# A change to a kernel

A Trainium2 kernel in raw Bass. Each change is traced through the code before it is run; then its result is given, and at the end why.

## The inputs

From the reference program:

~~~python
kernel_name = 'mk_gnn_preln_d1_gnn_r8_573406'
_drawn_inputs = setup_inputs
def setup_inputs(seed: int=0):
    np.random.seed(seed)
    _w = jnp.asarray
    def _rec_inputs():
        import jax
        import jax.numpy as jnp
        _gk = jax.random.key(seed)
        x = -0.000202 + 1 * jax.random.normal(jax.random.fold_in(_gk, 1), (6250, 128), jnp.float32)
        src = jax.random.randint(jax.random.fold_in(_gk, 2), (200000,), 0, 6250, jnp.int32)
        dst = jnp.minimum((6250 * jax.random.uniform(jax.random.fold_in(_gk, 3), (200000,)) ** 2.0).astype(jnp.int32), 49999)
        _o = jnp.argsort(dst, stable=True)
        src = src[_o]
        dst = dst[_o]
        edge_attr_128 = -5.16925e-05 + 1.00005 * jax.random.normal(jax.random.fold_in(_gk, 12), (200000, 128), jnp.float32)
        return (x, src, dst, edge_attr_128)
    x, src, dst, edge_attr_128 = _rec_inputs()
    def _L0_gnn_setup():
        import jax, jax.numpy as jnp
        import numpy as np
        C = 128
        N_NODES = 6250
        N_EDGES = 100000
        BN_EPS = 1e-05
        def batchnorm(h, w, b):
            mu = jnp.mean(h, axis=0)
            var = jnp.mean((h - mu) ** 2, axis=0)
            return (h - mu) * jax.lax.rsqrt(var + BN_EPS) * w + b
        key = jax.random.key(seed)
        ks = jax.random.split(key, 10)
        lim1 = 1.0 / np.sqrt(2 * C)
        lim2 = 1.0 / np.sqrt(2 * C)
        return {'x': jax.random.normal(ks[0], (N_NODES, C), dtype=jnp.float32), 'edge_index': jax.random.randint(ks[1], (2, N_EDGES), 0, N_NODES), 'edge_attr': jax.random.normal(ks[2], (N_EDGES, C), dtype=jnp.float32), 'u': jax.random.normal(ks[3], (256, C), dtype=jnp.float32), 'batch': jax.random.randint(ks[4], (N_NODES,), 0, 256), 'w1': jax.random.uniform(ks[5], (C, 2 * C), jnp.float32, -lim1, lim1), 'b1': jax.random.uniform(ks[6], (C,), jnp.float32, -lim1, lim1), 'bn1_w': jnp.ones((C,), jnp.float32), 'bn1_b': jnp.zeros((C,), jnp.float32), 'w2': jax.random.uniform(ks[7], (C, 2 * C), jnp.float32, -lim2, lim2), 'b2': jax.random.uniform(ks[8], (C,), jnp.float32, -lim2, lim2), 'bn2_w': jnp.ones((C,), jnp.float32), 'bn2_b': jnp.zeros((C,), jnp.float32)}
    _L0_gnn_all = _L0_gnn_setup()
    _L0_gnn_in = {k: v for k, v in _L0_gnn_all.items() if k in ('u', 'w1', 'b1', 'bn1_w', 'bn1_b', 'w2', 'b2', 'bn2_w', 'bn2_b')}
    del _L0_gnn_all
    return {'x': x, 'src': src, 'dst': dst, 'edge_attr_128': edge_attr_128, 'L0_gnn_u': _L0_gnn_in['u'], 'L0_gnn_w1': _L0_gnn_in['w1'], 'L0_gnn_b1': _L0_gnn_in['b1'], 'L0_gnn_bn1_w': _L0_gnn_in['bn1_w'], 'L0_gnn_bn1_b': _L0_gnn_in['bn1_b'], 'L0_gnn_w2': _L0_gnn_in['w2'], 'L0_gnn_b2': _L0_gnn_in['b2'], 'L0_gnn_bn2_w': _L0_gnn_in['bn2_w'], 'L0_gnn_bn2_b': _L0_gnn_in['bn2_b']}
def setup_inputs(seed=0):
    import zlib
    import numpy as np
    out = dict(_drawn_inputs(seed))
    spreads = {'L0_gnn_bn1_w': (1.0, 0.586),
     'L0_gnn_bn1_b': (0.0, 0.8),
     'L0_gnn_bn2_w': (1.0, 0.2),
     'L0_gnn_bn2_b': (0.0, 0.1)}
    factors = {'L0_gnn_b1': 8.0, 'L0_gnn_b2': 8.0}
    for name, (base, spread) in spreads.items():
        noise = np.random.default_rng([zlib.crc32(name.encode()), seed]).standard_normal(out[name].shape)
        drawn = base * np.exp(spread * noise) if base else spread * noise
        out[name] = jnp.asarray(drawn.astype(out[name].dtype))
    for name, factor in factors.items():
        out[name] = (out[name] * factor).astype(out[name].dtype)
    return out
~~~

## The kernel

This version passes the check below. Parts that the changes do not touch are left out, as marked.

~~~python
from contextlib import ExitStack
import concourse.bass as bass
from concourse import mybir
F32 = mybir.dt.float32
BF16 = mybir.dt.bfloat16
I32 = mybir.dt.int32
U32 = mybir.dt.uint32
ALU = mybir.AluOpType
ACT = mybir.ActivationFunctionType
AX_X = mybir.AxisListType.X
ds = bass.ds
P = 128
K = 4
GE = P * K
U = 12
H = 3
CU = U // H
EB = 6
NPS = 3
PU = U // 2
WIN = 48
HALF = 64
BANK = 512
LN_EPS = 1e-5
BN_EPS = 1e-5
LT = 7
def wait(eng, sem, value):
    if isinstance(value, int) and value <= 0:
        return
    eng.wait_ge(sem, value)
def norm(it, s, unroll):
    return it + s // unroll, s % unroll
def exists(it):
    return not (isinstance(it, int) and it < 0)
def gnn_kernel(nc, x, src, dst, edge_attr, w1, b1, bn1_w, bn1_b, w2, b2, bn2_w, bn2_b, out):
    N, C = x.shape
    E = edge_attr.shape[0]
    assert C == P
    NT = -(-N // P)
    NP = NT * P
    N_LAST = N - (NT - 1) * P
    LTURNS = NT // LT
    assert LTURNS * LT == NT
    FULL = E // GE
    TURNS = FULL // U
    SHORT = FULL - TURNS * U
    assert TURNS >= 3 and SHORT == EB and FULL % H == 0
    TAIL_ROWS = (E - FULL * GE) // K
    assert 0 < TAIL_ROWS < P and FULL * GE + TAIL_ROWS * K == E
    GROUPS = FULL + 1
    BLK = -(-GROUPS // P)
    B_ROWS = FULL - (BLK - 1) * P
    TAIL_E = TAIL_ROWS * K
    TAIL = (TURNS, SHORT)
    CHUNKS = FULL // H
    SWIN = BANK
    NWIN = -(-N // SWIN)
    TABLE = max(NWIN * SWIN, N + WIN)
    PARTS = TURNS - 1
    COLS = -(-N // PARTS)
    assert PARTS <= P and PARTS * COLS <= TABLE and 2 * COLS <= GROUPS * K
    CH = BANK
    CHF = N // CH
# ... lines 64 to 66 left out
    CH_TAIL = N - CHF * CH
    assert CH_TAIL <= P
    p_dram = nc.dram_tensor("p_table", [NP, C], F32, kind="Internal").ap()
    z_dram = nc.dram_tensor("z_edges", [CHUNKS + 1, P, H * GE], F32, kind="Internal").ap()
    cnt_dram = nc.dram_tensor("counts", [PARTS * COLS], F32, kind="Internal").ap()
    inv_dram = nc.dram_tensor("inverse_counts", [PARTS * COLS], F32, kind="Internal").ap()
    base_dram = nc.dram_tensor("base_row_dram", [BLK * P], I32, kind="Internal").ap()
    with ExitStack() as ctx:
        def sb(name, shape, dt=F32):
            return ctx.enter_context(nc.sbuf_tensor(name, shape, dt))
        def sem(name):
            return ctx.enter_context(nc.semaphore(name))
        ps = ctx.enter_context(nc.psum_tensor("ps", [P, 8, BANK], F32))
# ... lines 80 to 84 left out
        iota = sb("iota", [P, SWIN])
# ... lines 86 to 99 left out
        IB = BLK * GE
# ... lines 101 to 120 left out
        hot_bf = sb("hot_bf", [P, NPS, K, WIN], BF16)
        one_hot = sb("one_hot", [P, NPS, 2, K, HALF])
        win_rows = sb("win_rows", [P, 2, C])
        stats = sb("stats", [P, GROUPS, 6])
        src_space = src_idx[:, :, :].rearrange("p g k -> p (g k)").bitcast(F32)
# ... lines 126 to 178 left out
        e_turned = sem("e_turned")
        eT_ready = sem("eT_ready")
        z_ready = sem("z_ready")
        z_counted = sem("z_counted")
        z_saved = sem("z_saved")
        bn_step = sem("bn_step")
        bn_root = sem("bn_root")
        bn1_ready = sem("bn1_ready")
        cnt_hot = sem("cnt_hot")
        cnt_ready = sem("cnt_ready")
        cnt_added = sem("cnt_added")
        counts_cleared = sem("counts_cleared")
        z_in = [sem(f"z_in{c}") for c in range(CU)]
        lin_ready = sem("lin_ready")
        lin_turned = sem("lin_turned")
        exp_ready = sem("exp_ready")
        elu_ready = sem("elu_ready")
        hot_cleared = sem("hot_cleared")
        hot_ready = sem("hot_ready")
        win_ready = sem("win_ready")
        rows_copied = sem("rows_copied")
        win_turned = sem("win_turned")
        win_added = sem("win_added")
        slow_in = sem("slow_in")
        slow_exp = sem("slow_exp")
        slow_lin = sem("slow_lin")
        slow_elu = sem("slow_elu")
        slow_turned = sem("slow_turned")
        slow_edges = sem("slow_edges")
        slow_dst = sem("slow_dst")
        slow_hot = sem("slow_hot")
        slow_win = sem("slow_win")
        slow_added = sem("slow_added")
        cnt_out = sem("cnt_out")
        cnt_in = sem("cnt_in")
        cnt_step = sem("cnt_step")
        inv_out = sem("inv_out")
# ... lines 216 to 218 left out
        y_ready = sem("y_ready")
        y_kept = sem("y_kept")
        y_counted = sem("y_counted")
        bn2_ready = sem("bn2_ready")
        yexp_ready = sem("yexp_ready")
        ylin_ready = sem("ylin_ready")
        yelu_ready = sem("yelu_ready")
        yelu_turned = sem("yelu_turned")
        res_ready = sem("res_ready")
        res_out = [sem(f"res_out{s}") for s in range(U3)]
        e_full = edge_attr[0:FULL * GE, :].rearrange("(g p k) c -> p g (k c)", p=P, k=K)
        e_tail = edge_attr[FULL * GE:E, :].rearrange("(p k) c -> p (k c)", k=K)
        out_full = out[0:CHF * CH, :].rearrange("(n t p) c -> p n t c", p=P, t=CH // P)
        def count(it, s):
            return it * U + s
        edge_bank = [ps[:, b, :] for b in range(NPS)]
        z_bank = [ps[:, NPS + b, :] for b in range(NPS)]
        win_bank = [ps[:, 6 + b, :] for b in range(2)]
        y_bank = [ps[:, b, :] for b in range(U3)]
        turn_bank = [ps[:, U3 + b, :] for b in range(U3)]
        def uses(it, s, depth):
            return it * (U // depth) + s // depth
        def edge_turns(eng, turn):
            turn(0, U)
            with eng.Fori(1, TURNS) as it:
                turn(it, U)
            turn(TURNS, SHORT)
        def node_turns(eng, turn, first=0, last=LTURNS):
            turn(first)
            with eng.Fori(first + 1, last) as it:
                turn(it)
        def load_indices(eng, raw_idx, ids, landed):
            b0 = (BLK - 1) * P * GE
            eng.dma_start(raw_idx[:, 0:BLK - 1, :], ids[0:b0].rearrange("(j g e) -> g j e", g=P, e=GE)).then_inc(landed, 16)
            eng.dma_start(raw_idx[0:B_ROWS, BLK - 1, :], ids[b0:FULL * GE].rearrange("(g e) -> g e", e=GE)).then_inc(landed, 16)
            eng.dma_start(raw_idx[B_ROWS:B_ROWS + 1, BLK - 1, 0:TAIL_E],
                          ids[FULL * GE:E].rearrange("(g e) -> g e", g=1)).then_inc(landed, 16)
            eng.dma_start(raw_idx[B_ROWS:B_ROWS + 1, BLK - 1, TAIL_E:GE],
                          ids[FULL * GE:FULL * GE + GE - TAIL_E].rearrange("(g e) -> g e", g=1)).then_inc(landed, 16)
        def node_chunks(eng, step):
            for s in range(U3):
                step(0, s, CH)
            with eng.Fori(1, TURNS3) as it:
                for s in range(U3):
                    step(it, s, CH)
            step(TURNS3, 0, CH_TAIL)
        block = ctx.enter_context(nc.Block())
        @block.sync
        def _(sp):
            def load_x(t0, t1, landed):
                sp.dma_start(x_sb[:, t0:t1, :], x[t0 * P:t1 * P, :].rearrange("(t p) c -> p t c", p=P)).then_inc(landed, 16)
# ... lines 270 to 282 left out
            def turn_a(it):
                sp.wait_ge(p_added, it + 1)
                sp.dma_start(p_view[:, ds(it, 1), :, :].rearrange("p n t c -> p (n t) c"),
                             p_st.rearrange("p (t c) -> p t c", c=C)).then_inc(p_out, 16)
# ... lines 287 to 289 left out
            def load_edges(it, c):
                n = count(it, c * H)
                half = c % 2
                wait(sp, e_turned, n - EB + H)
                sp.dma_start(e_buf[:, half * H:(half + 1) * H, :], e_full[:, ds(n, H), :]).then_inc(e_in[half], 16)
            def store_z(it, c):
                half = c % 2
                wait(sp, z_saved, count(it, c * H + H))
                sp.dma_start(z_dram[ds(it * CU + c, 1), :, :].rearrange("n p f -> (n p) f"),
                             z_buf[:, half * H:(half + 1) * H, :].rearrange("p a b -> p (a b)")).then_inc(z_out[half], 16)
            def turn_b(it, groups, base_step=False):
                for c in range(groups // H):
                    load_edges(it, c)
                    if base_step and c == 1:
                        sp.wait_ge(base_ready, 1)
                        sp.dma_start(base_dram.rearrange("(j g) -> g j", g=P), base_i[:, :], allow_slow_non_contiguous=True).then_inc(base_out, 16)
                        sp.wait_ge(base_out, 16)
                        sp.dma_start(base_row[:, :], base_dram.rearrange("(o g) -> o g", o=1)).then_inc(base_in, 16)
                    before, slot = norm(it, c - 2, CU)
                    if exists(before):
                        store_z(before, slot)
            turn_b(0, U, base_step=True)
            with sp.Fori(1, TURNS) as it:
# ... lines 313 to 315 left out
            sp.wait_ge(e_turned, FULL - H)
            sp.dma_start(e_buf[0:TAIL_ROWS, 0, :], e_tail).then_inc(e_in[0], 16)
            for c in range(n_tail - 2, n_tail):
                store_z(TURNS, c)
# ... lines 320 to 324 left out
            def all_z_stored():
                sp.wait_ge(z_out[0], 16 * (CHUNKS // 2 + 1))
                sp.wait_ge(z_out[1], 16 * (CHUNKS // 2))
            def load_z(it, c):
                if isinstance(it, int) and it == 0 and c == 2:
                    all_z_stored()
                    sp.wait_ge(z_counted, GROUPS)
                wait(sp, lin_ready, (it - 1) * PU + -(-(c * H + H) // 2))
                sp.dma_start(zi_buf[:, c * H:(c + 1) * H, :].rearrange("p a b -> p (a b)"),
                             z_dram[ds(it * CU + c, 1), :, :].rearrange("n p f -> (n p) f")).then_inc(z_in[c], 16)
            def invert_counts():
                sp.dma_start(cnt_dram.rearrange("(o n) -> o n", o=1), agg[0:1, 1, 0:PARTS * COLS]).then_inc(cnt_out, 16)
                sp.wait_ge(cnt_out, 16)
                sp.dma_start(cnt_part, cnt_dram.rearrange("(p n) -> p n", p=PARTS)).then_inc(cnt_in, 16)
                sp.wait_ge(cnt_step, 3)
                sp.dma_start(inv_dram.rearrange("(p n) -> p n", p=PARTS), inv_part).then_inc(inv_out, 16)
            def take_inverse(n):
                sp.dma_start(agg[:, 1, ds(n * COLS, COLS)], inv_dram[ds(n * COLS, COLS)].partition_broadcast(P)).then_inc(inv_in, 16)
            def turn_c(it, groups):
                for c in range(groups // H):
                    load_z(it, c)
                    if not isinstance(it, int) and c == 0:
                        sp.wait_ge(inv_out, 16)
                        take_inverse(it - 1)
                if isinstance(it, int) and it == 0:
                    sp.wait_ge(cnt_added, GROUPS + 1)
                    invert_counts()
            sp.wait_ge(flag_ready, 1)
            wide = sp.value_load(flag[0:1, 0:1], min_val=0, max_val=N)
            with sp.If(wide < WIN):
                edge_turns(sp, turn_c)
                sp.wait_ge(lin_ready, (TURNS - 1) * PU + -(-(SHORT + 1) // 2))
                sp.dma_start(zi_buf[:, SHORT, 0:TAIL_E], z_dram[CHUNKS, :, 0:TAIL_E]).then_inc(z_in[SHORT // H], 16)
            with sp.Else():
                all_z_stored()
# ... lines 360 to 371 left out
            def store_res(it, s):
                wait(sp, res_ready, it * U3 + s + 1)
                sp.dma_start(out_full[:, ds(it * U3 + s, 1), :, :].rearrange("p n t c -> p (n t) c"),
                             res_buf[:, s, :].rearrange("p (t c) -> p t c", c=C)).then_inc(res_out[s], 16)
# ... lines 376 to 384 left out
        def _(pool):
# ... lines 386 to 408 left out
            def take_indices(it, c, n):
                for s in range(c * H, c * H + H):
                    wait(pool, g_in[s], 16 * K * it)
                pool.tensor_copy(idx_now[:, c * H:c * H + n, :], src_idx[:, ds(count(it, c * H), n), :]).then_inc(idx_copied, 1)
            def gather(s, rows):
                for k in range(K):
                    pool.indirect_dma_start(
                        out=g_buf[0:rows, s, k * C:(k + 1) * C], out_offset=None,
                        in_=p_dram[:, :],
                        in_offset=bass.IndirectOffsetOnAxis(ap=idx_now[0:rows, s, k:k + 1].bitcast(U32), axis=0),
                    ).then_inc(g_in[s], 16)
            def turn_b(it, groups):
                for c in range(groups // H):
                    pool.wait_ge(idx_copied, it * CU + c + 1)
                    wait(pool, z_ready, count(it - 1, c * H + H))
                    if isinstance(it, int) and it == 0 and c == 1:
                        pool.wait_ge(idx_kept, BLK)
                    if isinstance(it, int) and it == TURNS and c == groups // H - 1:
                        take_indices(TURNS, c + 1, 1)
                    else:
                        take_indices(*norm(it, c + 1, CU), H)
                    for s in range(c * H, c * H + H):
                        gather(s, P)
# ... lines 432 to 435 left out
            pool.wait_ge(idx_copied, CHUNKS + 1)
            pool.wait_ge(z_ready, count(TURNS - 1, SHORT + 1))
            gather(SHORT, TAIL_ROWS)
            pool.wait_ge(bn_step, 1)
# ... lines 440 to 442 left out
            def line(it, q, groups, cols):
                m = it * PU + q
                for c in sorted({2 * q // H, (2 * q + groups - 1) // H}):
                    pool.wait_ge(z_in[c], 16 * (it + 1))
                wait(pool, lin_turned, m - NPS + 1)
            def line_now(it, q, groups, cols):
                f = q % NPS * 2
                pool.tensor_scalar(f_buf[:, f:f + 2, :].rearrange("p a b -> p (a b)")[:, 0:cols],
                                   zi_buf[:, 2 * q:2 * q + 2, :].rearrange("p a b -> p (a b)")[:, 0:cols],
                                   bn_k[:, 1:2], bn_k[:, 4:5], ALU.mult, ALU.add).then_inc(lin_ready, 1)
            def turn_c(it, groups):
                for q in range(groups // 2):
                    after, slot = norm(it, q + 2, PU)
                    following = (after, slot, 2, 2 * GE)
                    if isinstance(it, int) and it == TURNS and slot == SHORT // 2:
                        following = (TURNS, slot, 1, TAIL_E)
                    ends = isinstance(it, int) and it == TURNS and slot > SHORT // 2
                    if not ends:
                        line(*following)
                        line_now(*following)
# ... lines 463 to 477 left out
            def ratio(it, s, cols):
                n = it * U3 + s
                cs = ds(n * CH, cols)
                wait(pool, mean_ready, n - U3 + 1)
                pool.tensor_tensor(ratio_buf[:, s, 0:cols], agg[:, 0, cs], agg[:, 1, cs], ALU.mult).then_inc(ratio_ready, 1)
# ... lines 483 to 488 left out
        def _(pe):
            pe.wait_ge(consts_ready, 6)
            pe.wait_ge(w_in, 32)
            for i, w in enumerate((w1_sb, w2_sb)):
                for j in range(2):
                    last = pe.transpose(ps[:, 6, (2 * i + j) * C:(2 * i + j + 1) * C], w[:, j * C:(j + 1) * C], ident[:, :])
            last.then_inc(w_turned, 1)
            def turn_indices(what, ready, value, first):
                pe.wait_ge(ready, value)
                for n in range(first, first + BLK):
                    if n >= 2:
                        pe.wait_ge(idx_kept, n - 1)
                    for k in range(K):
                        last = pe.transpose(ps[:, 7 - n % 2, k * P:(k + 1) * P], what[:, n - first, k:GE:K], ident[:, :])
                    last.then_inc(idx_turned, 1)
            tr_bank = ps[:, 0:2, :].rearrange("p a b -> p (a b)")
            p_bank = ps[:, 2:4, :].rearrange("p a b -> p (a b)")
            pe.wait_ge(wT_ready, 2)
            def turn_a(it):
                wait(pe, hT_copied, it)
                for t in range(LT):
                    pe.wait_ge(h_ready, it * LT + t + 1)
                    last = pe.transpose(tr_bank[:, t * P:(t + 1) * P], h_st[:, t * P:(t + 1) * P], ident[:, :])
                last.then_inc(h_turned, 1)
                pe.wait_ge(hT_copied, it + 1)
                wait(pe, p_added, it)
                for t in range(LT):
                    last = pe.matmul(p_bank[:, t * P:(t + 1) * P], hT_st[:, t * P:(t + 1) * P], wT[:, 0, :], start=True, stop=True)
                last.then_inc(p_product, 1)
            node_turns(pe, turn_a)
            turn_indices(src_f, idx_float, 1, 0)
# ... lines 520 to 522 left out
            pe.wait_ge(idx_kept, 3 * BLK)
            pe.transpose(ps[0:1, 6, 0:P], dspan1[:, 0:1], ident[:, :]).then_inc(span_turned, 1)
            pe.wait_ge(p_added, LTURNS)
            pe.wait_ge(flag_ready, 1)
            def turn_edges(it, s, rows):
                n = count(it, s)
                if s % H == 0:
                    pe.wait_ge(e_in[s // H % 2], 16 * (uses(it, s, EB) + 1))
                wait(pe, eT_ready, n - NPS + 1)
                for k in range(K):
                    last = pe.transpose(edge_bank[s % NPS][:, k * rows:(k + 1) * rows],
                                        e_buf[0:rows, s % EB, k * C:(k + 1) * C], ident[0:rows, 0:rows])
                last.then_inc(e_turned, 1)
            def product(it, s, rows):
                n = count(it, s)
                bank = z_bank[s % NPS]
                pe.wait_ge(eT_ready, n + 1)
                wait(pe, z_saved, n - NPS + 1)
                pe.matmul(bank[:, 0:K * rows], wT[:, 1, :], t_buf[:, s % NPS, 0:K * rows], start=True, stop=False)
                pe.wait_ge(g_in[s], 16 * K * (it + 1))
                for k in range(K):
                    last = pe.matmul(bank[:, k * rows:(k + 1) * rows], g_buf[0:rows, s, k * C:(k + 1) * C],
                                     ident[0:rows, 0:rows], start=False, stop=(k == K - 1))
                last.then_inc(z_ready, 1)
            def window_counts(it, s, rows):
                n = count(it, s)
                pe.wait_ge(cnt_hot, n + 1)
                wait(pe, cnt_added, n)
                for k in range(K):
                    last = pe.matmul(win_bank[s % 2][:, 0:WIN], ones_bf[0:rows, :], hot_bf[0:rows, s % NPS, k, :],
                                     start=(k == 0), stop=(k == K - 1))
                last.then_inc(cnt_ready, 1)
            def turn_b(it, groups):
                for s in range(groups):
                    if isinstance(it, int) and it == TURNS and s == groups - 1:
                        turn_edges(*TAIL, TAIL_ROWS)
                    else:
                        turn_edges(*norm(it, s + 1, U), P)
                    window_counts(it, s, P)
                    product(it, s, P)
            turn_edges(0, 0, P)
            edge_turns(pe, turn_b)
            window_counts(*TAIL, TAIL_ROWS)
            product(*TAIL, TAIL_ROWS)
            pe.wait_ge(z_saved, GROUPS)
            pe.wait_ge(cnt_added, GROUPS + 1)
            pair_bank = [ps[:, 2 * b:2 * b + 2, :] for b in range(2)]
            def turn_lines(it, q, groups, rows):
                m = it * PU + q
                f = q % NPS * 2
                pe.wait_ge(lin_ready, m + 1)
                wait(pe, elu_ready, m - 2 + 1)
                for g in range(groups):
                    for k in range(K):
                        last = pe.transpose(pair_bank[q % 2][0:rows, g, k * C:(k + 1) * C],
                                            f_buf[:, f + g, k * rows:(k + 1) * rows], ident[:, :])
                last.then_inc(lin_turned, 1)
            def windows(it, q, groups, rows):
                m = it * PU + q
                pe.wait_ge(elu_ready, m + 1)
                pe.wait_ge(hot_ready, m + 1)
                wait(pe, rows_copied, m - 2 + 1)
                for k in range(K):
                    for g in range(groups):
                        last = pe.matmul(ps[g * HALF:(g + 1) * HALF, 4 + q % 2, 0:C], one_hot[0:rows, q % NPS, g, k, :],
                                         m_buf[0:rows, q % NPS * 2 + g, k * C:(k + 1) * C],
                                         start=(k == 0), stop=(k == K - 1), tile_position=(0, g * HALF))
                last.then_inc(win_ready, 1)
            def turn_windows(it, q, groups):
                m = it * PU + q
                used = groups * HALF
                pe.wait_ge(rows_copied, m + 1)
                wait(pe, win_added, 2 * (m - 1))
                pe.transpose(ps[:, 6 + q % 2, 0:used], win_rows[0:used, q % 2, :], ident[0:used, 0:used]).then_inc(win_turned, 1)
            def turn_c(it, groups):
                for q in range(groups // 2):
                    turn_lines(it, q, 2, P)
                    before, slot = norm(it, q - 1, PU)
                    if exists(before):
                        windows(before, slot, 2, P)
                    before, slot = norm(it, q - 2, PU)
                    if exists(before):
                        turn_windows(before, slot, 2)
            pe.wait_ge(flag_ready, 1)
            wide = pe.value_load(flag[0:1, 0:1], min_val=0, max_val=N)
            with pe.If(wide < WIN):
                edge_turns(pe, turn_c)
                turn_lines(TURNS, SHORT // 2, 1, TAIL_ROWS)
                windows(TURNS, SHORT // 2 - 1, 2, P)
                turn_windows(TURNS, SHORT // 2 - 2, 2)
                windows(TURNS, SHORT // 2, 1, TAIL_ROWS)
                turn_windows(TURNS, SHORT // 2 - 1, 2)
                turn_windows(TURNS, SHORT // 2, 1)
            with pe.Else():
                def slow_group(n, rows):
                    pe.wait_ge(slow_elu, n + 2)
                    for k in range(K):
                        last = pe.transpose(edge_bank[0][0:rows, k * C:(k + 1) * C],
                                            z_buf[:, 0, k * rows:(k + 1) * rows], ident[:, :])
                    last.then_inc(slow_turned, 1)
                    with pe.Fori(0, NWIN) as w:
                        pe.wait_ge(slow_edges, n + 1)
                        step = n * NWIN + w
                        pe.wait_ge(slow_hot, step + 1)
                        pe.wait_ge(slow_added, step + 1)
                        hot = z_buf[0:rows, 2:2 + K, :]
                        for k in range(K):
                            pe.matmul(win_bank[0][:, :], g_buf[0:rows, 0, k * C:(k + 1) * C], hot[:, k, :],
                                      start=(k == 0), stop=(k == K - 1))
                        for k in range(K):
                            last = pe.matmul(win_bank[1][:, :], ones_bf[0:rows, :], hot[:, k, :].bitcast(BF16)[:, 1:2 * SWIN:2],
                                             start=(k == 0), stop=(k == K - 1))
                        last.then_inc(slow_win, 1)
                with pe.Fori(0, FULL) as n:
                    slow_group(n, P)
                slow_group(FULL, TAIL_ROWS)
            def node_product(it, s, cols):
                n = it * U3 + s
                pe.wait_ge(mean_ready, n + 1)
                wait(pe, y_kept, n - U3 + 1)
                cs = ds(n * CH, cols)
                pe.matmul(y_bank[s][:, 0:cols], wT[:, 2, :], hT[:, cs], start=True, stop=False)
                pe.matmul(y_bank[s][:, 0:cols], wT[:, 3, :], t_buf[:, s, 0:cols], start=False, stop=True).then_inc(y_ready, 1)
            def turn_nodes(it, s, cols):
                n = it * U3 + s
                pe.wait_ge(yelu_ready, n + 1)
                wait(pe, res_ready, n - U3 + 1)
                for t in range(-(-cols // P)):
                    rows = min(P, cols - t * P)
                    last = pe.transpose(turn_bank[s][0:rows, t * C:(t + 1) * C], node_buf[:, s, t * P:t * P + rows], ident[:, :])
                last.then_inc(yelu_turned, 1)
            node_chunks(pe, node_product)
            node_chunks(pe, turn_nodes)
        @block.scalar
        def _(act):
# ... lines 658 to 660 left out
            def keep_indices(kept, first):
                for n in range(first, first + BLK):
                    j = n - first
                    act.wait_ge(idx_turned, n + 1)
                    size = min(P, GROUPS - j * P)
                    act.activation(kept[:, j * P:j * P + size, :].rearrange("p g k -> p k g"),
                                   ps[:, 7 - n % 2, :].rearrange("p (k g) -> p k g", k=K)[:, :, 0:size], ACT.Copy).then_inc(idx_kept, 1)
            tr_bank = ps[:, 0:2, :].rearrange("p a b -> p (a b)")
            def rectify(it):
                act.wait_ge(ln_ready, it + 1)
                wait(act, h_turned, it)
                for t in range(LT):
                    act.activation(h_st[:, t * P:(t + 1) * P], x_sb[:, ds(it * LT + t, 1), :].rearrange("p n c -> p (n c)"),
                                   ACT.Relu, bias=ln_bias[:, ds(it * LT + t, 1)], scale=rstd[:, ds(it * LT + t, 1)]).then_inc(h_ready, 1)
            def copy_hT(it):
                act.wait_ge(h_turned, it + 1)
                wait(act, p_product, it)
                wait(act, hT_saved, it)
                act.activation(hT_st, tr_bank[:, 0:LT * P], ACT.Copy).then_inc(hT_copied, 1)
            def turn_a(it):
                rectify(it)
                copy_hT(it)
# ... lines 683 to 686 left out
            def keep_eT(it, s, rows):
                n = count(it, s)
                act.wait_ge(e_turned, n + 1)
                wait(act, z_ready, n - NPS + 1)
                act.activation(t_buf[:, s % NPS, 0:K * rows], edge_bank[s % NPS][:, 0:K * rows], ACT.Copy).then_inc(eT_ready, 1)
            def keep_z(it, s, rows):
                n = count(it, s)
                act.wait_ge(z_ready, n + 1)
                if s % H == 0:
                    wait(act, z_out[s // H % 2], 16 * uses(it, s, EB))
                wait(act, z_counted, n - EB + 1)
                act.activation(z_buf[:, s % EB, 0:K * rows], z_bank[s % NPS][:, 0:K * rows], ACT.Copy).then_inc(z_saved, 1)
            def turn_b(it, groups):
                for s in range(groups):
                    keep_eT(it, s, P)
                    before, slot = norm(it, s - 1, U)
                    if exists(before):
                        keep_z(before, slot, P)
            edge_turns(act, turn_b)
            keep_eT(*TAIL, TAIL_ROWS)
            keep_z(TURNS, SHORT - 1, P)
            keep_z(*TAIL, TAIL_ROWS)
            def exponent(it, q, groups, rows):
                m = it * PU + q
                act.wait_ge(lin_turned, m + 1)
                wait(act, win_ready, m - NPS + 1)
                f = q % NPS * 2
                b = q % 2 * 2
                act.activation(m_buf[0:rows, f:f + groups, :], ps[0:rows, b:b + groups, :], ACT.Exp,
                               bias=minus_one[0:rows, 0:1]).then_inc(exp_ready, 1)
            def copy_rows(it, q, groups):
                m = it * PU + q
                used = groups * HALF
                act.wait_ge(win_ready, m + 1)
                wait(act, win_turned, m - 2 + 1)
                act.activation(win_rows[0:used, q % 2, :], ps[0:used, 4 + q % 2, 0:C], ACT.Copy).then_inc(rows_copied, 1)
            def turn_c(it, groups):
                for q in range(groups // 2):
                    before, slot = norm(it, q - 2, PU)
                    if exists(before):
                        copy_rows(before, slot, 2)
                    exponent(it, q, 2, P)
            act.wait_ge(flag_ready, 1)
            wide = act.value_load(flag[0:1, 0:1], min_val=0, max_val=N)
            act.wait_ge(bn1_ready, 1)
            with act.If(wide < WIN):
                edge_turns(act, turn_c)
                copy_rows(TURNS, SHORT // 2 - 2, 2)
                exponent(TURNS, SHORT // 2, 1, TAIL_ROWS)
                copy_rows(TURNS, SHORT // 2 - 1, 2)
                copy_rows(TURNS, SHORT // 2, 1)
            with act.Else():
                def slow_group(n, rows):
                    act.wait_ge(slow_in, 16 * (n + 1))
                    act.activation(t_buf[:, 0, 0:K * rows], e_buf[:, 0, 0:K * rows], ACT.Exp,
                                   bias=bn_k[:, 3:4], scale=bn_k[:, 1:2]).then_inc(slow_exp, 1)
                    act.wait_ge(slow_turned, n + 2)
                    act.wait_ge(slow_win, n * NWIN + 1)
                    act.activation(g_buf[0:rows, 0, :], edge_bank[0][0:rows, :], ACT.Copy).then_inc(slow_edges, 1)
                with act.Fori(0, FULL) as n:
                    slow_group(n, P)
                slow_group(FULL, TAIL_ROWS)
            def keep_y(it, s, cols):
                n = it * U3 + s
                act.wait_ge(y_ready, n + 1)
                act.activation(hT[:, ds(n * CH, cols)], y_bank[s][:, 0:cols], ACT.Identity, bias=vecs[:, 2:3]).then_inc(y_kept, 1)
            def node_exponent(it, s, cols):
                n = it * U3 + s
                wait(act, yelu_turned, n - U3 + 1)
                act.activation(t_buf[:, s, 0:cols], hT[:, ds(n * CH, cols)], ACT.Exp,
                               bias=bn2_k[:, 3:4], scale=bn2_k[:, 1:2]).then_inc(yexp_ready, 1)
                act.activation(node_buf[:, s, 0:cols], hT[:, ds(n * CH, cols)], ACT.Identity,
                               bias=bn2_k[:, 4:5], scale=bn2_k[:, 1:2]).then_inc(ylin_ready, 1)
# ... lines 760 to 763 left out
        def _(dve):
            p_bank = ps[:, 2:4, :].rearrange("p a b -> p (a b)")
            def layer_statistics(it):
                for t in range(it * LT, it * LT + LT):
                    dve.bn_stats(ln_st[:, t, :], x_sb[:, t, :])
                dve.drain()
                for t in range(it * LT, it * LT + LT):
                    dve.bn_aggr(ln_mv[:, t, :], ln_st[:, t, :]).then_inc(ln_step, 1)
            def node_table(it):
                dve.wait_ge(hT_copied, it + 1)
                dve.tensor_copy(hT[:, ds(it * LT * P, LT * P)], hT_st).then_inc(hT_saved, 1)
                dve.wait_ge(p_product, it + 1)
                wait(dve, p_out, 16 * it)
                dve.tensor_tensor(p_st.rearrange("p (t c) -> p t c", c=C), p_bank[:, 0:LT * P].rearrange("p (t c) -> p t c", c=C),
                                  b1_rows[:, :].unsqueeze(1).to_broadcast([P, LT, C]), ALU.add).then_inc(p_added, 1)
            dve.wait_ge(x_first, 16)
            layer_statistics(0)
            dve.wait_ge(w_turned, 1)
            dve.tensor_copy(wT[:, 0:3, :].rearrange("p a b -> p (a b)"), ps[:, 6, 0:3 * C]).then_inc(wT_ready, 1)
            dve.tensor_scalar(wT[:, 3, :], ps[:, 6, 3 * C:4 * C], -1.0, None, ALU.mult).then_inc(wT_ready, 1)
            AHEAD = 3
            dve.wait_ge(x_second, 16)
# ... lines 786 to 798 left out
            dve.tensor_copy(dst_f, dst_raw).then_inc(idx_float, 1)
            dve.wait_ge(idx_float, 2)
            dve.tensor_reduce(dmin[:, :], dst_f, AX_X, ALU.min).then_inc(dminmax, 1)
            dve.tensor_reduce(dmax[:, :], dst_f, AX_X, ALU.max).then_inc(dminmax, 1)
            dve.wait_ge(dminmax, 2)
            for j in range(BLK):
                dve.tensor_scalar(rel_f[:, j, :], dst_f[:, j, :], dmin[:, j:j + 1], None, ALU.subtract).then_inc(rel_ready, 1)
            dve.tensor_copy(base_i[:, :], dmin[:, :]).then_inc(base_ready, 1)
            dve.tensor_tensor(dspan[:, :], dmax[:, :], dmin[:, :], ALU.subtract).then_inc(span_step, 1)
            dve.wait_ge(span_step, 1)
            dve.tensor_reduce(dspan1[:, :], dspan[:, :], AX_X, ALU.max).then_inc(span_step, 1)
            dve.wait_ge(span_turned, 1)
            dve.tensor_reduce(span_all[:, :], ps[0:1, 6, 0:P], AX_X, ALU.max).then_inc(span_step, 1)
            dve.wait_ge(span_step, 3)
            dve.tensor_copy(flag[:, :], span_all[:, :]).then_inc(flag_ready, 1)
            dve.wait_ge(idx_kept, 3 * BLK)
            dve.memset(agg_flat, 0.0).then_inc(cnt_added, 1)
            dve.memset(one_hot[:, :, :, :, :].rearrange("p n g k w -> p (n g k w)"), 0.0).then_inc(hot_cleared, 1)
            dve.wait_ge(hot_cleared, 1)
            dve.wait_ge(base_in, 16)
            def statistics(it, s, rows):
                n = count(it, s)
                dve.wait_ge(z_saved, n + 1)
                dve.bn_stats(stats[:, ds(n, 1), :].rearrange("p n f -> p (n f)"), z_buf[:, s % EB, 0:K * rows]).then_inc(z_counted, 1)
            def hot(matrix, n, groups, rows):
                return dve.tensor_tensor(
                    matrix,
                    rel_dst[0:rows, ds(n, groups), :].rearrange("p n k -> p (n k)").unsqueeze(2).to_broadcast([rows, groups * K, WIN]),
                    iota[0:rows, 0:WIN].unsqueeze(1).to_broadcast([rows, groups * K, WIN]),
                    ALU.is_equal)
            def count_hot(it, s, rows):
                n = count(it, s)
                wait(dve, cnt_ready, n - NPS + 1)
                hot(hot_bf[0:rows, s % NPS, :, :], n, 1, rows).then_inc(cnt_hot, 1)
            def add_counts(it, s):
                n = count(it, s)
                base = dve.value_load(base_row[0:1, ds(n, 1)], min_val=0, max_val=N - 1)
                dve.wait_ge(cnt_ready, n + 1)
                dve.wait_ge(cnt_added, n + 1)
                table = agg[:, 1, ds(base, WIN)]
                dve.tensor_tensor(table, table, win_bank[s % 2][:, 0:WIN], ALU.add).then_inc(cnt_added, 1)
            def turn_b(it, groups):
                for s in range(groups):
                    count_hot(it, s, P)
                    before, slot = norm(it, s - 1, U)
                    if exists(before):
                        add_counts(before, slot)
                        statistics(before, slot, P)
            edge_turns(dve, turn_b)
            count_hot(*TAIL, TAIL_ROWS)
            add_counts(TURNS, SHORT - 1)
            statistics(TURNS, SHORT - 1, P)
            add_counts(*TAIL)
            statistics(*TAIL, TAIL_ROWS)
            def bn_constants(mv, k, weight, bias, first, root):
                dve.wait_ge(bn_root, root)
                dve.tensor_tensor(k[:, 1:2], k[:, 0:1], weight, ALU.mult).then_inc(bn_step, 1)
                dve.wait_ge(bn_step, first + 1)
                dve.tensor_tensor(k[:, 2:3], mv[:, 0:1], k[:, 1:2], ALU.mult).then_inc(bn_step, 1)
                dve.wait_ge(bn_step, first + 2)
                dve.tensor_tensor(k[:, 3:4], bias, k[:, 2:3], ALU.subtract).then_inc(bn_step, 1)
                dve.wait_ge(bn_step, first + 3)
                dve.tensor_scalar(k[:, 4:5], k[:, 3:4], 1.0, None, ALU.add).then_inc(bn_step, 1)
                dve.wait_ge(bn_step, first + 4)
            dve.wait_ge(z_counted, GROUPS)
            dve.bn_aggr(bn_mv[:, :], stats[:, :, :].rearrange("p n f -> p (n f)")).then_inc(bn_step, 1)
            bn_constants(bn_mv, bn_k, vecs[:, 0:1], vecs[:, 1:2], 1, 2)
            dve.engine_nop().then_inc(bn1_ready, 1)
            def elu(it, q, groups, rows):
                m = it * PU + q
                f = q % NPS * 2
                b = q % 2 * 2
                edges = m_buf[0:rows, f:f + groups, :]
                dve.wait_ge(exp_ready, m + 1)
                dve.scalar_tensor_tensor(out=edges, in0=edges, scalar=1.0, in1=ps[0:rows, b:b + groups, :],
                                         op0=ALU.min, op1=ALU.max).then_inc(elu_ready, 1)
            def sum_hot(it, q, groups, rows):
                m = it * PU + q
                wait(dve, win_ready, m - NPS + 1)
                hot(one_hot[0:rows, q % NPS, 0:groups, :, 0:WIN].rearrange("p g k w -> p (g k) w"),
                    count(it, 2 * q), groups, rows).then_inc(hot_ready, 1)
            def add_window(it, q, g):
                n = count(it, 2 * q + g)
                base = dve.value_load(base_row[0:1, ds(n, 1)], min_val=0, max_val=N - 1)
                dve.wait_ge(win_turned, it * PU + q + 1)
                wait(dve, win_added, n)
                table = agg[:, 0, ds(base, WIN)]
                dve.tensor_tensor(table, table, ps[:, 6 + q % 2, g * HALF:g * HALF + WIN], ALU.add).then_inc(win_added, 1)
            def invert_counts():
                dve.wait_ge(cnt_in, 16)
                dve.tensor_scalar(inv_part, cnt_part, 1.0, None, ALU.max).then_inc(cnt_step, 1)
                dve.wait_ge(cnt_step, 1)
                dve.reciprocal(inv_part, inv_part).then_inc(cnt_step, 1)
                dve.wait_ge(cnt_step, 2)
                dve.scalar_tensor_tensor(out=inv_part, in0=cnt_part, scalar=1.0, in1=inv_part, op0=ALU.min, op1=ALU.mult).then_inc(cnt_step, 1)
            LAG_C = 3
            def turn_c(it, groups):
                for q in range(groups // 2):
                    elu(it, q, 2, P)
                    if isinstance(it, int) and it == 0 and q == 2:
                        invert_counts()
                    before, slot = norm(it, q - LAG_C, PU)
                    if exists(before):
                        add_window(before, slot, 0)
                    if isinstance(it, int) and it == TURNS and q == SHORT // 2 - 1:
                        sum_hot(TURNS, SHORT // 2, 1, TAIL_ROWS)
                    else:
                        sum_hot(*norm(it, q + 1, PU), 2, P)
                    if exists(before):
                        add_window(before, slot, 1)
            wide = dve.value_load(flag[0:1, 0:1], min_val=0, max_val=N)
            with dve.If(wide < WIN):
                sum_hot(0, 0, 2, P)
                edge_turns(dve, turn_c)
                elu(TURNS, SHORT // 2, 1, TAIL_ROWS)
                for q in range(SHORT // 2 - LAG_C, SHORT // 2):
                    for g in range(2):
                        add_window(*norm(TURNS, q, PU), g)
                add_window(TURNS, SHORT // 2, 0)
            with dve.Else():
                for ahead in (slow_elu, slow_turned, slow_win):
                    dve.engine_nop().then_inc(ahead, 1)
                dve.wait_ge(cnt_added, GROUPS + 1)
                dve.memset(agg[:, 1, :], 0.0).then_inc(slow_added, 1)
                dve.wait_ge(slow_added, 1)
                def slow_group(n, rows):
                    line = z_buf[:, 0, 0:K * rows]
                    now = one_hot[:, 0, 0, 0, 0:K]
                    dve.wait_ge(slow_in, 16 * (n + 1))
                    dve.wait_ge(slow_turned, n + 1)
                    dve.tensor_scalar(line, e_buf[:, 0, 0:K * rows], bn_k[:, 1:2], bn_k[:, 4:5], ALU.mult, ALU.add).then_inc(slow_lin, 1)
# ... lines 930 to 934 left out
                    with dve.Fori(0, NWIN) as w:
# ... lines 936 to 938 left out
                        for k in range(K):
                            last = dve.tensor_scalar(z_buf[:, 2 + k, :], iota[:, :], now[:, k:k + 1], None, ALU.is_equal)
                        last.then_inc(slow_hot, 1)
                        dve.wait_ge(slow_hot, step + 1)
                        dve.tensor_scalar(now, now, float(SWIN), None, ALU.subtract).then_inc(slow_dst, 1)
                        dve.wait_ge(slow_win, step + 2)
                        table = agg[:, :, ds(w * SWIN, SWIN)]
                        dve.tensor_tensor(table, table, ps[:, 6:8, :], ALU.add).then_inc(slow_added, 1)
                        dve.wait_ge(slow_added, step + 2)
                with dve.Fori(0, FULL) as n:
                    slow_group(n, P)
                slow_group(FULL, TAIL_ROWS)
                invert_counts()
            def mean(it, s, cols):
                n = it * U3 + s
                dve.wait_ge(ratio_ready, n + 1)
                wait(dve, y_ready, n - U3 + 1)
                dve.scalar_tensor_tensor(out=t_buf[:, s, 0:cols], in0=agg[:, 1, ds(n * CH, cols)], scalar=0.0,
                                         in1=ratio_buf[:, s, 0:cols], op0=ALU.is_gt, op1=ALU.subtract).then_inc(mean_ready, 1)
            def node_statistics(it, s, cols):
                n = it * U3 + s
                dve.wait_ge(y_kept, n + 1)
                dve.bn_stats(stats2[:, ds(n, 1), :].rearrange("p n f -> p (n f)"), hT[:, ds(n * CH, cols)]).then_inc(y_counted, 1)
            def node_elu(it, s, cols):
                n = it * U3 + s
                line = node_buf[:, s, 0:cols]
                dve.wait_ge(ylin_ready, n + 1)
                dve.wait_ge(yexp_ready, n + 1)
                dve.scalar_tensor_tensor(out=line, in0=t_buf[:, s, 0:cols], scalar=1.0, in1=line,
                                         op0=ALU.min, op1=ALU.max).then_inc(yelu_ready, 1)
            def residual(it, s, cols):
                n = it * U3 + s
                tiles = -(-cols // P)
                rows = min(P, cols)
                dve.wait_ge(yelu_turned, n + 1)
                wait(dve, res_out[s], 16 * it)
                dve.scalar_tensor_tensor(out=res_buf[0:rows, s, 0:tiles * C], in0=turn_bank[s][0:rows, 0:tiles * C], scalar=-1.0,
                                         in1=x_sb[0:rows, ds(n * (CH // P), tiles), :].rearrange("p t c -> p (t c)"),
                                         op0=ALU.add, op1=ALU.add).then_inc(res_ready, 1)
            LAG = 2
            for first, second in ((mean, node_statistics), (node_elu, residual)):
                def turn_nodes(it, chunks, cols):
                    for s in range(chunks):
                        first(it, s, cols)
                        before, slot = norm(it, s - LAG, U3)
                        if exists(before):
                            second(before, slot, CH)
                turn_nodes(0, U3, CH)
# ... lines 987 to 996 left out
_INS = ["x", "src", "dst", "edge_attr_128", "L0_gnn_w1", "L0_gnn_b1", "L0_gnn_bn1_w", "L0_gnn_bn1_b",
        "L0_gnn_w2", "L0_gnn_b2", "L0_gnn_bn2_w", "L0_gnn_bn2_b"]
def kernel(**inputs):
# ... lines 1000 to 1005 left out
    for name in _INS:
        a = _np.ascontiguousarray(inputs[name])
        arrays[f"in_{name}"] = a
        args.append(nc.dram_tensor(f"in_{name}", a.shape, _mybir.dt.from_np(a.dtype), kind="ExternalInput").ap())
    shape = inputs["x"].shape
    args.append(nc.dram_tensor("out_0", shape, _mybir.dt.float32, kind="ExternalOutput").ap())
# ... lines 1012 to 1015 left out
~~~

## The check

Each version is built for the chip and then run in the instruction-level simulator with its race detector on. The run must end, and the outputs must be finite and agree with the reference within bounds. A version can fail by a data race, a semaphore race, a deadlock, NaN or inf, wrong values, a read of memory that it has not written, or a refusal by the build. The simulator fills memory that was never written with NaN and refuses most reads of bytes that still belong to an earlier tile. The race detector takes semaphore waits and drains, with what follows from them, as order. Queue order serves between TensorE's matmuls and transposes, except in the row-tile case below; on another engine it does not order a compute instruction's write after an earlier compute instruction's read, whatever the distance. It also counts as data races, when nothing orders them, two engines on one PSUM bank and 32-partition quadrant, reads included; two matmuls from different row tiles of one tiling mode into one bank and quadrant; and two Pool instructions in which different Q7 cores both read or both write the same 16 partitions, the cores being counted from each operand's start partition. A wait on an engine's compute instruction covers its earlier compute instructions. Most reads of SBUF or PSUM bytes last written under another tensor's name are refused, padding included.

## Change 1, to the kernel above

~~~diff
--- before.py
+++ after.py
@@ -194,6 +194,7 @@
         exp_ready = sem("exp_ready")
         elu_ready = sem("elu_ready")
         hot_cleared = sem("hot_cleared")
+        iota_kept = sem("iota_kept")
         hot_ready = sem("hot_ready")
         win_ready = sem("win_ready")
         rows_copied = sem("rows_copied")
@@ -234,6 +235,7 @@
         edge_bank = [ps[:, b, :] for b in range(NPS)]
         z_bank = [ps[:, NPS + b, :] for b in range(NPS)]
         win_bank = [ps[:, 6 + b, :] for b in range(2)]
+        iota_row = ps[:, 5, 0:WIN]
         y_bank = [ps[:, b, :] for b in range(U3)]
         turn_bank = [ps[:, U3 + b, :] for b in range(U3)]
         def uses(it, s, depth):
@@ -581,10 +583,10 @@
                 m = it * PU + q
                 pe.wait_ge(elu_ready, m + 1)
                 pe.wait_ge(hot_ready, m + 1)
-                wait(pe, rows_copied, m - 2 + 1)
+                wait(pe, rows_copied, m)
                 for k in range(K):
                     for g in range(groups):
-                        last = pe.matmul(ps[g * HALF:(g + 1) * HALF, 4 + q % 2, 0:C], one_hot[0:rows, q % NPS, g, k, :],
+                        last = pe.matmul(ps[g * HALF:(g + 1) * HALF, 4, 0:C], one_hot[0:rows, q % NPS, g, k, :],
                                          m_buf[0:rows, q % NPS * 2 + g, k * C:(k + 1) * C],
                                          start=(k == 0), stop=(k == K - 1), tile_position=(0, g * HALF))
                 last.then_inc(win_ready, 1)
@@ -597,10 +599,10 @@
             def turn_c(it, groups):
                 for q in range(groups // 2):
                     turn_lines(it, q, 2, P)
-                    before, slot = norm(it, q - 1, PU)
+                    before, slot = norm(it, q - 2, PU)
                     if exists(before):
                         windows(before, slot, 2, P)
-                    before, slot = norm(it, q - 2, PU)
+                    before, slot = norm(it, q - 3, PU)
                     if exists(before):
                         turn_windows(before, slot, 2)
             pe.wait_ge(flag_ready, 1)
@@ -608,6 +610,8 @@
             with pe.If(wide < WIN):
                 edge_turns(pe, turn_c)
                 turn_lines(TURNS, SHORT // 2, 1, TAIL_ROWS)
+                windows(TURNS, SHORT // 2 - 2, 2, P)
+                turn_windows(TURNS, SHORT // 2 - 3, 2)
                 windows(TURNS, SHORT // 2 - 1, 2, P)
                 turn_windows(TURNS, SHORT // 2 - 2, 2)
                 windows(TURNS, SHORT // 2, 1, TAIL_ROWS)
@@ -719,20 +723,20 @@
                 used = groups * HALF
                 act.wait_ge(win_ready, m + 1)
                 wait(act, win_turned, m - 2 + 1)
-                act.activation(win_rows[0:used, q % 2, :], ps[0:used, 4 + q % 2, 0:C], ACT.Copy).then_inc(rows_copied, 1)
+                act.activation(win_rows[0:used, q % 2, :], ps[0:used, 4, 0:C], ACT.Copy).then_inc(rows_copied, 1)
             def turn_c(it, groups):
                 for q in range(groups // 2):
+                    exponent(it, q, 2, P)
                     before, slot = norm(it, q - 2, PU)
                     if exists(before):
                         copy_rows(before, slot, 2)
-                    exponent(it, q, 2, P)
             act.wait_ge(flag_ready, 1)
             wide = act.value_load(flag[0:1, 0:1], min_val=0, max_val=N)
             act.wait_ge(bn1_ready, 1)
             with act.If(wide < WIN):
                 edge_turns(act, turn_c)
+                exponent(TURNS, SHORT // 2, 1, TAIL_ROWS)
                 copy_rows(TURNS, SHORT // 2 - 2, 2)
-                exponent(TURNS, SHORT // 2, 1, TAIL_ROWS)
                 copy_rows(TURNS, SHORT // 2 - 1, 2)
                 copy_rows(TURNS, SHORT // 2, 1)
             with act.Else():
@@ -820,16 +824,16 @@
                 n = count(it, s)
                 dve.wait_ge(z_saved, n + 1)
                 dve.bn_stats(stats[:, ds(n, 1), :].rearrange("p n f -> p (n f)"), z_buf[:, s % EB, 0:K * rows]).then_inc(z_counted, 1)
-            def hot(matrix, n, groups, rows):
+            def hot(matrix, n, groups, rows, columns):
                 return dve.tensor_tensor(
                     matrix,
                     rel_dst[0:rows, ds(n, groups), :].rearrange("p n k -> p (n k)").unsqueeze(2).to_broadcast([rows, groups * K, WIN]),
-                    iota[0:rows, 0:WIN].unsqueeze(1).to_broadcast([rows, groups * K, WIN]),
+                    columns[0:rows, :].unsqueeze(1).to_broadcast([rows, groups * K, WIN]),
                     ALU.is_equal)
             def count_hot(it, s, rows):
                 n = count(it, s)
                 wait(dve, cnt_ready, n - NPS + 1)
-                hot(hot_bf[0:rows, s % NPS, :, :], n, 1, rows).then_inc(cnt_hot, 1)
+                hot(hot_bf[0:rows, s % NPS, :, :], n, 1, rows, iota[:, 0:WIN]).then_inc(cnt_hot, 1)
             def add_counts(it, s):
                 n = count(it, s)
                 base = dve.value_load(base_row[0:1, ds(n, 1)], min_val=0, max_val=N - 1)
@@ -876,7 +880,7 @@
                 m = it * PU + q
                 wait(dve, win_ready, m - NPS + 1)
                 hot(one_hot[0:rows, q % NPS, 0:groups, :, 0:WIN].rearrange("p g k w -> p (g k) w"),
-                    count(it, 2 * q), groups, rows).then_inc(hot_ready, 1)
+                    count(it, 2 * q), groups, rows, iota_row).then_inc(hot_ready, 1)
             def add_window(it, q, g):
                 n = count(it, 2 * q + g)
                 base = dve.value_load(base_row[0:1, ds(n, 1)], min_val=0, max_val=N - 1)
@@ -908,6 +912,8 @@
                         add_window(before, slot, 1)
             wide = dve.value_load(flag[0:1, 0:1], min_val=0, max_val=N)
             with dve.If(wide < WIN):
+                dve.tensor_copy(iota_row, iota[:, 0:WIN]).then_inc(iota_kept, 1)
+                dve.wait_ge(iota_kept, 1)
                 sum_hot(0, 0, 2, P)
                 edge_turns(dve, turn_c)
                 elu(TURNS, SHORT // 2, 1, TAIL_ROWS)
~~~

### Trace

1. The diff, hunk by hunk.
- `iota_kept`: one new semaphore.
- `iota_row = ps[:, 5, 0:WIN]`: 48 fp32 columns of PSUM bank 5 on 128 partitions.
- `windows` (PE): output moves from bank `4 + q % 2` to bank 4, and the wait becomes `rows_copied >= m`.
- PE `turn_c`: `windows` lags by 2 and `turn_windows` by 3. The tail gains `windows(TURNS, 1)` and `turn_windows(TURNS, 0)`.
- `copy_rows` (ACT) reads bank 4. `exponent` now precedes `copy_rows`, in the loop and in the tail.
- `hot` takes `columns`. `count_hot` passes `iota[:, 0:WIN]` and `sum_hot` passes `iota_row`.
- DVE fast branch: `tensor_copy(iota_row, iota[:, 0:WIN])` and a wait on `iota_kept`.

2. Constants: E = 200000 and GE = 512 give FULL = 390, TURNS = 32, SHORT = 6 and TAIL_ROWS = 80. PU = 6, NPS = 3 and SHORT // 2 = 3. One turn holds pairs q = 0..5; the last holds 0..2 plus the 80-row pair 3, so m runs from 0 to 195. Since PU is divisible by 2 and by 3, `q % 2` equals m % 2 and `q % 3` equals m % 3.

3. Is the new semaphore sound? Only the DVE increments `iota_kept`, once, and only the DVE waits for 1. The printed semaphores number on the order of a hundred against the Trainium skill's 256 per NeuronCore.

4. Is bank 5 free when the copy is issued? `z_bank[2]` is bank 5, written by `product` and read by ACT in `keep_z`. In `statistics(*TAIL)` the DVE has waited `z_saved >= 391`, then `z_counted >= GROUPS`. ACT increments `z_saved` on the reading activation, itself after `z_ready` from PE's last matmul of the group. So every pass-B access to bank 5 precedes the copy.

5. Does anything touch bank 5 while it holds the row? In pass C `pair_bank` covers banks 0..3, `windows` writes 4, `turn_windows` writes 6 and 7. ACT reads 0..3 and 4. The DVE reads 0..3, 5, 6 and 7. No access of PE or ACT remains on bank 5, so neither the values nor the bank rule is disturbed. Pool only touches SBUF there.

6. What of the node phase? U3's definition is left out, but `turn_bank` uses `U3 + b` below 8 banks, so U3 is at most 4 and `y_bank` stays within 0..3. A `turn_bank` may be bank 5. PE writes it after `yelu_ready`, a DVE instruction issued after all `sum_hot` calls. That wait covers the earlier reads.

7. Are the operands legal? The copy writes fp32 to PSUM, which VectorE may do. In `hot`, `rel_dst` lies in SBUF and `iota_row` in PSUM; the PSUM page of the Trainium skill permits one PSUM tensor input per VectorE instruction, and there is exactly one. The tail slices `columns[0:80, :]`, giving [80, 1→4, 48] against output [80, 4, 48]. A full pair gives [128, 8, 48]. All 128 x 48 elements are written under `ps` before the first `sum_hot`, and `dve.wait_ge(iota_kept, 1)` closes the same-engine read after write. The source `iota` was already used by `count_hot`. The values are unconverted fp32, so equality is unchanged.

8. Does one window bank suffice? `windows(m)` waits `rows_copied >= m`. At m = 0 the wait is skipped, and bank 4's earlier user `z_bank[1]` is finished by `pe.wait_ge(z_saved, GROUPS)`. At m = 1 it needs copy 0 done; at m = 100, copies 0..99; at m = 195, copies 0..194. Each copy reads bank 4 and increments on itself. ACT's `win_ready >= m + 1` orders the read after the matmuls. The two groups g write partitions 0..63 and 64..127, separate quadrants, both on row tile 0, so `start` on one does not clear the other's bits.

9. Can the stricter wait close a cycle? For iteration m, the order is:
- PE: turn_lines(m) [lin_ready m+1, elu_ready m-1], windows(m-2) [elu_ready m-1, hot_ready m-1, rows_copied m-2], turn_windows(m-3) [rows_copied m-2, win_added 2(m-4)].
- ACT: exponent(m) [lin_turned m+1, win_ready m-2], copy_rows(m-2) [win_ready m-1, win_turned m-3].
- DVE: elu(m) [exp_ready m+1], add_window(m-3, 0) [win_turned m-2], sum_hot(m+1) [win_ready m-1], add_window(m-3, 1).
- Pool: line m+2 [lin_turned m].

10. Trips by hand. m = 0: turn_lines, exponent, elu, then sum_hot(1) with no wait. m = 1: the same with sum_hot(2), whose wait is 0. m = 2: turn_lines(2) needs elu_ready 1, present; windows(0) needs elu 1 and hot 1; exponent(2) has wait 0; copy_rows(0) needs win_ready 1; sum_hot(3) needs win_ready 1 from windows(0). m = 3: windows(1) needs rows_copied 1 from ACT's iteration 2; turn_windows(0) needs the same; exponent(3) needs win_ready 1; add_window(0, 0) needs win_turned 1.

11. A middle trip, m = 100: windows(98) needs rows_copied 98, the copy of 97, from ACT's iteration 99. That follows exponent(99), whose lin_turned 100 is from PE's iteration 99. turn_windows(97) needs win_added 192, meaning pairs 0..95, done in DVE iteration 98. That DVE iteration needs win_turned 96 and win_ready 97, from PE iteration 98. Every dependency points to an earlier iteration or an earlier item of this one.

12. The tail. The loop leaves PE after windows(192) and turn_windows(191). Then come turn_lines(195), windows(193), turn_windows(192), windows(194), turn_windows(193), windows(195), turn_windows(194), turn_windows(195). Each pair occurs once and in order. ACT runs exponent(195), needing win_ready 193 from windows(192), then copies 193, 194 and 195. windows(194) needs rows_copied 194, the copy of 193, which needs win_ready 194 from windows(193). Its win_turned 192 is from turn_windows(191). copy_rows(195) needs win_turned 194, supplied by turn_windows(193), before windows(195) on PE. DVE sum_hot(195) needs win_ready 193, present. No cycle appears.

13. Do the greater lags overrun buffers? `m_buf` slot m % 3 is last read by windows(m-3), and exponent(m) waits `win_ready >= m-2`. `one_hot` has the same guard in `sum_hot`. `win_rows` slot m % 2 was read by turn_windows(m-2), guarded by `win_turned >= m-1`. Bank 6 + m % 2 is reused after `win_added >= 2(m-1)`, both adds of m-2. `pair_bank` m % 2 is guarded by `elu_ready >= m-1`, and `f_buf` by `lin_turned >= m-2`. None relied on the old ACT order.

14. Do negative indices behave? In turn 0, `norm(0, q-3)` gives it = -1 for q < 3 and `exists` drops it. In the Fori at it = 1, q = 0, the pairs become (0, 4) and (0, 3), both already computed.

15. Slow branch: parts of `slow_group` are left out, so an unseen caller of `hot` cannot be excluded. The printed slow lines compare against `iota[:, :]` directly and keep banks 6 and 7. They show no dependence on the changed names.

16. Weighing: no step leaves an unguarded access. The riskiest is the reuse of bank 5 for a constant beside the single-buffered bank 4, closed by `z_saved >= GROUPS` before the copy and by `wait(pe, rows_copied, m)`. The forecast is a pass.

Verdict before the run: it passes the check (chance of passing: 92 in 100).

### Result

The version passed the check. It also gave the right result on a Trainium2 chip.

## Why change 1 passed

A near version failed with a data race:

~~~text
PsumBankConflict: PSUM bank conflict (core 0): DVE READ(ps) and the earlier PE WRITE(ps) both use PSUM bank 7, partitions 0-31, and nothing orders them: the earlier instruction is PE instruction #176 and engine DVE is only synchronized with PE instructions through #168.
Prior Instruction I-1915 :  PE Matmult out=[dt.float32@ps_set+3584:[[4096, 128], [1, 48]]] in=[dt.bfloat16@hot_bf_set+336:[[576, 128], [1, 48]], dt.bfloat16@ones_bf_set:[[128, 128], [1, 128]]] start_tensor_calc=False stop_tensor_calc=True tile_size=(128, 128) tile_position=(0, 0)  update:S[cnt_ready]++1
[cut]
~~~

From that version to this one:

~~~diff
--- before.py
+++ after.py
@@ -236,5 +236,5 @@
         z_bank = [ps[:, NPS + b, :] for b in range(NPS)]
         win_bank = [ps[:, 6 + b, :] for b in range(2)]
-        iota_row = ps[:, 7, 256:256 + WIN]
+        iota_row = ps[:, 5, 0:WIN]
         y_bank = [ps[:, b, :] for b in range(U3)]
         turn_bank = [ps[:, U3 + b, :] for b in range(U3)]
@@ -584,8 +584,8 @@
                 pe.wait_ge(elu_ready, m + 1)
                 pe.wait_ge(hot_ready, m + 1)
-                wait(pe, rows_copied, m - 2 + 1)
+                wait(pe, rows_copied, m)
                 for k in range(K):
                     for g in range(groups):
-                        last = pe.matmul(ps[g * HALF:(g + 1) * HALF, 4 + q % 2, 0:C], one_hot[0:rows, q % NPS, g, k, :],
+                        last = pe.matmul(ps[g * HALF:(g + 1) * HALF, 4, 0:C], one_hot[0:rows, q % NPS, g, k, :],
                                          m_buf[0:rows, q % NPS * 2 + g, k * C:(k + 1) * C],
                                          start=(k == 0), stop=(k == K - 1), tile_position=(0, g * HALF))
@@ -724,5 +724,5 @@
                 act.wait_ge(win_ready, m + 1)
                 wait(act, win_turned, m - 2 + 1)
-                act.activation(win_rows[0:used, q % 2, :], ps[0:used, 4 + q % 2, 0:C], ACT.Copy).then_inc(rows_copied, 1)
+                act.activation(win_rows[0:used, q % 2, :], ps[0:used, 4, 0:C], ACT.Copy).then_inc(rows_copied, 1)
             def turn_c(it, groups):
                 for q in range(groups // 2):
@@ -819,7 +819,5 @@
             dve.memset(agg_flat, 0.0).then_inc(cnt_added, 1)
             dve.memset(one_hot[:, :, :, :, :].rearrange("p n g k w -> p (n g k w)"), 0.0).then_inc(hot_cleared, 1)
-            dve.tensor_copy(iota_row, iota[:, 0:WIN]).then_inc(iota_kept, 1)
             dve.wait_ge(hot_cleared, 1)
-            dve.wait_ge(iota_kept, 1)
             dve.wait_ge(base_in, 16)
             def statistics(it, s, rows):
@@ -827,14 +825,14 @@
                 dve.wait_ge(z_saved, n + 1)
                 dve.bn_stats(stats[:, ds(n, 1), :].rearrange("p n f -> p (n f)"), z_buf[:, s % EB, 0:K * rows]).then_inc(z_counted, 1)
-            def hot(matrix, n, groups, rows):
+            def hot(matrix, n, groups, rows, columns):
                 return dve.tensor_tensor(
                     matrix,
                     rel_dst[0:rows, ds(n, groups), :].rearrange("p n k -> p (n k)").unsqueeze(2).to_broadcast([rows, groups * K, WIN]),
-                    iota_row[0:rows, :].unsqueeze(1).to_broadcast([rows, groups * K, WIN]),
+                    columns[0:rows, :].unsqueeze(1).to_broadcast([rows, groups * K, WIN]),
                     ALU.is_equal)
             def count_hot(it, s, rows):
                 n = count(it, s)
                 wait(dve, cnt_ready, n - NPS + 1)
-                hot(hot_bf[0:rows, s % NPS, :, :], n, 1, rows).then_inc(cnt_hot, 1)
+                hot(hot_bf[0:rows, s % NPS, :, :], n, 1, rows, iota[:, 0:WIN]).then_inc(cnt_hot, 1)
             def add_counts(it, s):
                 n = count(it, s)
@@ -883,5 +881,5 @@
                 wait(dve, win_ready, m - NPS + 1)
                 hot(one_hot[0:rows, q % NPS, 0:groups, :, 0:WIN].rearrange("p g k w -> p (g k) w"),
-                    count(it, 2 * q), groups, rows).then_inc(hot_ready, 1)
+                    count(it, 2 * q), groups, rows, iota_row).then_inc(hot_ready, 1)
             def add_window(it, q, g):
                 n = count(it, 2 * q + g)
@@ -915,4 +913,6 @@
             wide = dve.value_load(flag[0:1, 0:1], min_val=0, max_val=N)
             with dve.If(wide < WIN):
+                dve.tensor_copy(iota_row, iota[:, 0:WIN]).then_inc(iota_kept, 1)
+                dve.wait_ge(iota_kept, 1)
                 sum_hot(0, 0, 2, P)
                 edge_turns(dve, turn_c)
~~~

The delicate point is a constant in PSUM read by the DVE while PE works. Two accesses by different engines to one bank and quadrant must be ordered, whatever the columns; this rule comes from the check's text and the Trainium skill's PSUM page.

The near version kept `iota_row` in bank 7 and read it in every `hot`. The message names a PE matmul from `hot_bf` into offset 3584 = 7 × 512 that increments `cnt_ready`, so it is `window_counts` on `win_bank[1]`. Its 336 = 192 + 144 is slot 1, k = 3. The DVE read is that of `count_hot(n)`: its own `wait(dve, cnt_ready, n - NPS + 1)` covers groups up to n - 3, and the `add_counts` of group n - 2 before it covers one more, so the matmuls of group n - 1 stay unordered. `add_counts` itself reads a bank only after its group's `cnt_ready`. Disjoint columns did not help.

Here `count_hot` passes `iota[:, 0:WIN]`, in SBUF, so pass B reads no constant from PSUM. The copy into bank 5 comes in the fast branch, after `dve.wait_ge(z_counted, GROUPS)`, whose statistics follow `z_saved`, hence after the last use of `z_bank[2]`. In pass C `windows` and `copy_rows` use only bank 4, leaving bank 5 to the DVE. Bank 4 is reused only after `wait(pe, rows_copied, m)`.

The trace in hindsight. The forecast was right. Steps 4 and 5 decided it: bank 5 is finished with by `z_saved` before the copy, and no other engine enters it in pass C. Steps 8 to 12 recount correctly, including copies 0..193 before windows(194). Step 14 is false in "both already computed": at it = 1, q = 0, m is 6, and that very trip issues windows(4) and turn_windows(3); turn 0 ended with windows(3) and turn_windows(2). Its verdict on indices stands. Step 6 rested on the left-out definition of U3 and step 15 on left-out `slow_group` lines. The pass settles the node-phase doubt for the simulator; whether the slow branch ran is not shown. The trace never says outright that `count_hot` had to stay on SBUF, though steps 1 and 7 show it does.

To carry over. When a constant moves into PSUM, list every phase in which it is read and check that no other engine touches that bank and quadrant, at any column, without order from the copy to the last read.
